# A change to a kernel

A Trainium2 kernel in raw Bass. Each change is traced through the code before it is run; then its result is given, and at the end why.

## The inputs

The reference program's inputs, by name, type and shape:

~~~text
x: float32 [16, 128, 256]
cond_2048: float32 [16, 256]
L0_cond_Wq: float32 [128, 128]
L0_cond_Wo: float32 [128, 128]
L1_cond_ada_w: float32 [256, 1536]
L1_cond_ada_b: float32 [1536]
L1_cond_qkv_w: float32 [256, 6144]
L1_cond_qkv_b: float32 [6144]
L1_cond_out_w: float32 [2048, 256]
L1_cond_out_b: float32 [256]
L1_cond_ffn_w1: float32 [256, 1024]
L1_cond_ffn_b1: float32 [1024]
L1_cond_ffn_w2: float32 [1024, 256]
L1_cond_ffn_b2: float32 [256]
~~~

## The kernel

This version passes the check below. Parts that the changes do not touch are left out, as marked.

~~~python
from contextlib import ExitStack
import concourse.bass as bass
from concourse import mybir
ALU = mybir.AluOpType
ACT = mybir.ActivationFunctionType
F32 = mybir.dt.float32
F32R = mybir.dt.float32r
I32 = mybir.dt.int32
AX_X = mybir.AxisListType.X
P = 128
B, T, DIM = 16, 128, 256
NH, DK = 8, 16
UNITS = B // 2 * 4
NEG = -1e30
H, DH = 16, 128
KT = DIM // P
# ... lines 17 to 19 left out
GB = 4
NG = B // GB
GT = GB * T
# ... lines 23 to 28 left out
SC = DH ** -0.5
# ... lines 30 to 33 left out
C_AQ, C_AK, C_BH, C_RA, C_RB, C_CA, C_CB, C_ID = 0, 1, 2, 3, 4, 5, 6, 8
def wait(eng, sem, value):
    if not isinstance(value, int) or value > 0:
        eng.wait_ge(sem, value)
def build(nc, x, cond, Wq, Wo, ada_w, ada_b, qkv_w, qkv_b, out_w, out_b, ffn_w1, ffn_b1, ffn_w2, ffn_b2, consts, out):
# ... lines 39 to 41 left out
    def sb(ctx, name, shape, dt=F32):
        return ctx.enter_context(nc.sbuf_tensor(name, shape, dt))
    with top:
# ... lines 45 to 58 left out
        psum = [top.enter_context(nc.psum_tensor(f"bank{i}", [P, 512], F32)) for i in range(4)]
# ... lines 60 to 65 left out
        kept = nc.dram_tensor("kept", (B, T, DIM), F32).ap()
        saved, act_x2, dve_x2 = (sem(n) for n in ("saved", "act_x2", "dve_x2"))
        norm2 = Norm(sem, sb, top, "two")
        x2f = sb(top, "x2f", [P, KT, B * T])
# ... lines 70 to 86 left out
        last = nc.scalar.activation(junk(b), X[:, bass.ds(g * GB + b, 1), :].rearrange("p o d -> p (o d)"), ACT.Identity,
                                    accum_out=norm.sums[:, b:b + 1])
# ... lines 89 to 96 left out
        last = nc.scalar.activation(junk(b), X[:, bass.ds(g * GB + b, 1), :].rearrange("p o d -> p (o d)"), ACT.Square,
                                    bias=norm.mean[:, b:b + 1], accum_out=norm.squares[:, b:b + 1])
# ... lines 99 to 117 left out
        last = dve.tensor_scalar(xn[:, b, :], X[:, bass.ds(g * GB + b, 1), :].rearrange("p o d -> p (o d)"),
                                 norm.mean[:, b:b + 1], norm.rst[:, b:b + 1], ALU.add, ALU.mult)
    return last
def first_block(nc, sem, sb, x, cond, Wq, Wo, ada_w, ada_b, qkv_w, qkv_b, out_w, out_b, ffn_b1, ffn_b2,
# ... lines 122 to 124 left out
    with ExitStack() as ctx:
# ... lines 126 to 161 left out
        NGR = UNITS // 4
        def run(eng, step):
            for n in range(-5, 4):
                step(n // 4, n % 4)
            with eng.Fori(1, NGR - 2) as g:
# ... lines 167 to 170 left out
        def unit(g, t, ahead):
            u = g * 4 + t + ahead
            if isinstance(u, int) and not 0 <= u < UNITS:
                return None, None
            return u, (t + ahead) % 4
        def pair(g):
            return not isinstance(g, int) or 0 <= g < NGR
        with nc.Block() as block:
            @block.sync
            def _(sp):
# ... lines 181 to 199 left out
                for dst, src, n in ((adab, ada_b, 12), (ob, out_b, KT), (b1, ffn_b1, MC), (b2, ffn_b2, KT)):
                    sp.dma_start(dst[:, :], src.rearrange("(n p) -> p n", p=P),
# ... lines 202 to 204 left out
                for c in range(W_COLS // CHUNK):
# ... lines 206 to 209 left out
                    if c < QKV_COLS // CHUNK:
                        k, n = divmod(c, 3 * INNER // CHUNK)
                        src = qkv_v[:, k, n * CHUNK:(n + 1) * CHUNK]
                        dst = stage[:, c % 2, :]
                    else:
                        n = c - QKV_COLS // CHUNK
                        src = outw_v[:, n * 4:n * 4 + 4, :]
                        dst = stage[:, c % 2, :].rearrange("p (h n) -> p h n", h=4)
                    if c % 2 == 0 and c // 2 + 1 < NGR:
                        mask(c // 2 + 1)
                    sp.dma_start(dst, src).then_inc(l_st[c % 2], 16)
                    if c % 2 == 1 and c // 2 + 1 < NGR:
                        statics(c // 2 + 1)
            @block.gpsimd
            def _(pool):
# ... lines 225 to 228 left out
                def step(g, t):
                    u, j = unit(g, t, 4)
                    if u is not None:
# ... lines 232 to 238 left out
                    if n is not None:
# ... lines 240 to 245 left out
            def _(pe):
# ... lines 247 to 302 left out
                def step(g, t):
# ... lines 304 to 307 left out
                    if isinstance(g, int) and g == -1 and t >= 2:
                        modulations(t - 2)
                    if u1 is not None:
# ... lines 311 to 321 left out
                    if u2 is not None:
                        wait(pe, pool_st, u2 + 1)
                        scores(u2, j2, 0)
                    if n is not None:
                        if t == 0:
                            wait(pe, act_v, g + 1)
                            wait(pe, act_o, 2 * g)
                            if isinstance(g, int) and g == 0:
# ... lines 330 to 332 left out
                    if u1 is not None:
                        wait(pe, dve_q2, u1 + 1)
                        shifted(u1, j1, 0)
                    if t < 2 and pair(g - 1):
                        wait(pe, act_o, 2 * g + t - 1)
                        if u1 is None:
                            wait(pe, *((dve_x, g - 1), (dve_ctx, 2 * g - 1))[t])
                        for half in range(2):
                            for qt in range(2):
                                last = nc.tensor.transpose(tbank[:, (2 * qt + half) * P:(2 * qt + half + 1) * P],
                                                           oT[:, t, (2 * half + qt) * P:(2 * half + qt + 1) * P], ident)
                        last.then_inc(pe_oT, 1)
                    if t == 2 and pair(g - 1):
                        wait(pe, dve_ctx, 2 * g)
                        for i in range(4):
                            last = nc.tensor.transpose(tbank[:, i * P:(i + 1) * P], ctxs[:, i, :], ident)
                        last.then_inc(pe_ctxT, 1)
                    if t == 3 and pair(g - 1):
                        wait(pe, act_ctxT, g)
                        nc.tensor.matmul(tbank[:, :], wqoT[:, 1, :], ctxT[:, :], start=True,
                                         stop=True).then_inc(pe_out, 1)
                    if u2 is not None:
                        scores(u2, j2, 1)
                    if t == 3 and pair(g + 1):
                        if pair(g - 1):
                            wait(pe, dve_x, g)
                        values(g + 1)
                    if u1 is not None:
                        shifted(u1, j1, 1)
                    if u5 is not None:
                        wait(pe, dve_st, u5)
                        if isinstance(u5, int) and u5 == 4:
                            pe.wait_ge(l_x, 16)
                        nc.tensor.matmul(vbank[:, :].rearrange("p (b d) -> p b d", b=2), wst[:, j5, :],
                                         X[:, bass.ds((g + (t + 5) // 4) * 2, 2), :], start=True,
                                         stop=True).then_inc(pe_proj, 1)
                run(pe, step)
            @block.scalar
            def _(act):
                act.wait_ge(l_cst, 16)
                nc.scalar.copy(identr[:, :], ident).then_inc(act_ident, 1)
                def sums(g, b):
                    wait(act, pe_pv, 4 * g + 4)
                    nc.scalar.copy(oT[:, b, :], O[b][:, :]).then_inc(act_o, 1)
                def step(g, t):
                    n, _ = unit(g, t, 0)
                    u, _ = unit(g, t, 1)
                    u4, _ = unit(g, t, 4)
                    if u4 is not None:
                        wait(act, pe_proj, u4 + 1)
                        nc.scalar.activation(hs[:, :], vbank[:, :], ACT.Identity,
                                             bias=cst[:, C_BH:C_BH + 1]).then_inc(act_h, 1)
                    if t == 0 and pair(g + 1):
                        wait(act, pool_st, 4 * g + 4)
                        wait(act, l_mb, 16 * (g + 2))
                        nc.scalar.activation(R[:, :], mb[:, :], ACT.Identity, bias=cst[:, C_RB:C_RB + 1],
                                             scale=cst[:, C_RA:C_RA + 1])
                        nc.scalar.activation(C[:, :], mb[:, :], ACT.Identity, bias=cst[:, C_CB:C_CB + 1],
                                             scale=cst[:, C_CA:C_CA + 1]).then_inc(act_rc, 1)
                    def exponentials(b):
                        wait(act, pe_st, 2 * u + b + 1)
                        if isinstance(u, int) and u == 0 and b == 0:
                            act.wait_ge(pe_ada, 2)
                        wait(act, pe_pv, u)
                        nc.scalar.activation(pt[:, b, :], ring[:, 2:4, :], ACT.Exp,
                                             scale=DK ** -0.5).then_inc(act_exp, 1)
                    if u is not None:
                        exponentials(0)
                    if t == 2 and pair(g - 1):
                        wait(act, pe_ctxT, g)
                        nc.scalar.copy(ctxT[:, :], tbank[:, :]).then_inc(act_ctxT, 1)
                    if t == 3 and pair(g):
                        sums(g, 0)
                    if n is not None:
                        wait(act, l_st[t // 2], 16 * (g + 1))
                        nc.scalar.copy(w_hi[:, bass.ds(n * 512, 512)],
                                       stage[:, t // 2, t % 2 * 512:t % 2 * 512 + 512]).then_inc(act_hi, 1)
                    if t == 3 and pair(g + 1):
                        wait(act, pe_v, g + 2)
                        if isinstance(g, int) and g == -1:
                            act.wait_ge(pool_set, 1)
                        nc.scalar.copy(V[:, :, :, 0:DK],
# ... lines 415 to 428 stand in the diff
                count = [0]
                def chain(ins):
                    count[0] += 1
                    ins.then_inc(set_done, 1)
                    dve.wait_ge(set_done, count[0])
                dve.wait_ge(pe_wT, 1)
                chain(dve.tensor_copy(wqoT[:, :, :], tbank[:, 0:256].rearrange("p (i n) -> p i n", i=2)))
                dve.tensor_copy(cndT[:, :, :], tbank[:, 256:256 + KT * B].rearrange("p (k n) -> p k n", k=KT)
                                ).then_inc(wT_done, 1)
                dve.wait_ge(pool_set, 1)
                wv = wst[:, :, :].rearrange("p j (s e d) -> p (j s) e d", s=2, d=DK)
                for slot in range(3):
                    last = dve.tensor_copy(wv[:, :, slot, :], wqoT[:, 0, :].rearrange("p (h d) -> p h d", h=NH))
                last.then_inc(wst_done, 1)
                def modulated():
                    dve.wait_ge(pe_ada, 2)
                    dve.wait_ge(l_small, 80)
                    chain(dve.tensor_tensor(ada[:, :, :], O[1][:, 0:12 * B].rearrange("p (m b) -> p m b", m=12),
                                            adab[:, :, None].to_broadcast([P, 12, B]), ALU.add))
                    chain(dve.tensor_scalar(ada[:, 2:4, :], ada[:, 2:4, :], 1.0, None, ALU.add))
                    chain(dve.tensor_scalar(ada[:, 8:10, :], ada[:, 8:10, :], 1.0, None, ALU.add))
                    chain(dve.tensor_tensor(gb1[:, :, :], ada[:, 4:6, :], ob[:, :, None].to_broadcast([P, KT, B]), ALU.mult))
                    chain(dve.tensor_tensor(gb2[:, :, :], ada[:, 10:12, :], b2[:, :, None].to_broadcast([P, KT, B]),
                                            ALU.mult))
                    dve.tensor_scalar(qb_s[:, :], qkvb[:, 0, :], SC, None, ALU.mult).then_inc(ada_done, 1)
                def step(g, t):
                    u, ju = unit(g, t, 1)
                    if u is not None:
                        wait(dve, pe_t, u + 1)
                        dve.tensor_tensor(qst2[:, :], tbank[:, :], qst[:, ju, :].bitcast(F32),
                                          ALU.add).then_inc(dve_q2, 1)
                    u2, _ = unit(g, t, 2)
                    def maxima(b):
                        wait(dve, pe_s, 2 * u2 + b + 1)
                        dst = mcol[:, 2 * b:2 * b + 2, :].rearrange("p q (s r) -> p s q r", s=2)[
                            :, :, :, ROWS_ONE + 1]
                        src = ring[:, 0:2, :].rearrange("p s (q k) -> p s q k", q=2)
                        dve.tensor_reduce(dst, src, AX_X, ALU.max, negate=True).then_inc(dve_max, 1)
                    if u2 is not None:
                        maxima(0)
                    u, ju = unit(g, t, 4)
                    if u is not None:
                        wait(dve, act_h, u + 1)
                        h = hs[:, :].bitcast(F32)
                        dve.scalar_tensor_tensor(qst[:, ju, :], h, cst[:, C_AQ:C_AQ + 1], vbank[:, :],
                                                 ALU.mult, ALU.add)
                        dve.scalar_tensor_tensor(kst[:, ju, :], h, cst[:, C_AK:C_AK + 1], vbank[:, :],
                                                 ALU.mult, ALU.add).then_inc(dve_st, 1)
                    if t < 2 and pair(g - 1):
                        wait(dve, pe_oT, 2 * g + t - 1)
                        ov = tbank[:, :].rearrange("p (h d) -> p h d", d=HP)
                        dve.reciprocal(rin[:, t, :], ov[:, :, DK]).then_inc(dve_rin, 1)
                        wait(dve, dve_rin, 2 * g + t - 1)
                        ctx_v = ctxs[:, 2 * t:2 * t + 2, :].rearrange("p q (f a n) -> p (q f) a n", f=2, a=2)
                        ov_v = ov.rearrange("p (x a e) d -> p x a e d", a=2, e=2)
                        rin_v = rin[:, t, :].rearrange("p (x a e) -> p x a e", a=2, e=2)
                        for a in range(2):
                            last = dve.tensor_tensor(ctx_v[:, :, (a + t) % 2, :].rearrange("p x (e d) -> p x e d", e=2),
                                                     ov_v[:, :, a, :, 0:DK],
                                                     rin_v[:, :, a, :, None].to_broadcast([P, 4, 2, DK]), ALU.mult)
                        last.then_inc(dve_ctx, 1)
                    if t == 3 and pair(g - 1):
                        wait(dve, pe_out, g)
                        xg = X[:, bass.ds(g * 2 - 2, 2), :]
                        dve.tensor_tensor(xg, tbank[:, :].rearrange("p (b d) -> p b d", b=2), xg,
                                          ALU.add).then_inc(dve_x, 1)
                    if u2 is not None:
# ... lines 496 to 504 stand in the diff
    terms = [(w, x, k) for k in ks for w, x in ((w_hi, x_hi), (w_hi, x_lo), (w_lo, x_hi))]
    for i, (w, x, k) in enumerate(terms):
        last = nc.tensor.matmul(bank, w(k), x(k), start=(start and i == 0), stop=(stop and i == len(terms) - 1))
    return last
def attention(nc, sem, sb, kept, saved, norm1, norm2, X, w_hi, w_lo, ada, gb1, qkvb, qb_s, ident,
              banks, ffn_w1, ffn_w2, x2f, act_x2, dve_x2):
    UN = NG * H
    Qb, Kb, Vb, Sb, Tb, Ob = banks[0:6]
    Yb = banks[6:8]
    with ExitStack() as ctx:
        x1f = sb(ctx, "x1f", [P, KT, GT])
        x1h = sb(ctx, "x1h", [P, KT, GT], F32R)
        x1l = sb(ctx, "x1l", [P, KT, GT], F32R)
        Q = sb(ctx, "Q", [P, 2, GT])
        K = sb(ctx, "K", [P, 2, GT])
        V = sb(ctx, "Vv", [P, 2, GB, 2 * DH])
        probs = sb(ctx, "probs", [P, 2, GB, T])
        pT = sb(ctx, "pT", [P, GT])
        oh = sb(ctx, "oh", [P, GT], F32R)
        ol = sb(ctx, "ol", [P, GT], F32R)
        yg = sb(ctx, "yg", [P, KT, GT])
        raw = sb(ctx, "raw", [P, 512])
        xn = yg[:, :, :].rearrange("p k (b d) -> p (k b) d", d=DIM)
        nm = sb(ctx, "nm", [P, 2, GB])
        sums = sb(ctx, "sums", [P, 2, GB])
        rinv = sb(ctx, "rinv", [P, 2, GB])
        (act_x1, dve_x1, pe_q, act_q, pe_k, act_k, pe_vv, dve_v, pe_sc, dve_mx, act_ex, dve_ri, pool_p, pe_pt, dve_pt,
         pe_o, act_oh, dve_ol, pe_y, act_y, dve_y, pe_yt, dve_xa, dve_n1, pe_n1, act_m1, dve_m1, dve_n2, pe_n2,
         act_m2, dve_m2, l_ffn, act_fhi, pool_flo) = (sem(n) for n in (
             "act_x1", "dve_x1", "pe_q", "act_q", "pe_k", "act_k", "pe_vv", "dve_v", "pe_sc", "dve_mx", "act_ex",
             "dve_ri", "pool_p", "pe_pt", "dve_pt", "pe_o", "act_oh", "dve_ol", "pe_y", "act_y", "dve_y", "pe_yt",
             "dve_xa", "dve_n1", "pe_n1", "act_m1", "dve_m1", "dve_n2", "pe_n2", "act_m2", "dve_m2", "l_ffn", "act_fhi",
             "pool_flo"))
        N1, N2 = (8, 9), (13, 14)
        def run(eng, step):
            step(-1, H - 1)
            for h in range(H):
                step(0, h)
            with eng.Fori(1, NG - 1) as g:
                for h in range(H):
                    step(g, h)
            for h in range(H):
                step(NG - 1, h)
            for h in range(4):
                step(NG, h)
        def unit(g, h, ahead):
            u = g * H + h + ahead
            if isinstance(u, int) and not 0 <= u < UN:
                return None
            return u
        def group(g):
            return not isinstance(g, int) or 0 <= g < NG
        with nc.Block() as block:
            @block.sync
            def _(sp):
                sp.dma_start(kept.rearrange("b p d -> p b d"), X[:, :, :]).then_inc(saved, 16)
                w2 = ffn_w2.rearrange("(c p) n -> p c n", p=P)
                for i in range(8):
                    if i:
                        sp.wait_ge(pool_flo, i)
                    k, half = divmod(i, 2)
                    if k < KT:
                        sp.dma_start(raw[:, :], ffn_w1[k * P:(k + 1) * P, half * 512:half * 512 + 512]
                                     ).then_inc(l_ffn, 16)
                    else:
                        c = (i - 2 * KT) * 2
                        sp.dma_start(raw[:, :].rearrange("p (c n) -> p c n", n=DIM), w2[:, c:c + 2, :]
# ... lines 572 to 587 stand in the diff
                        return lambda k: t[:, k * 3 * INNER + part * INNER + hd * DH:
                                           k * 3 * INNER + part * INNER + (hd + 1) * DH]
                    return products(nc, bank[:, :], w(w_hi), w(w_lo), lambda k: x1h[:, k, :], lambda k: x1l[:, k, :],
                                    True, True, range(KT))
                def step(g, h):
                    n, prev, nxt = unit(g, h, 0), unit(g, h, -1), unit(g, h, 1)
                    hn = (h + 1) % H
                    if prev is not None:
                        wait(pe, pool_p, prev + 1)
                        wait(pe, dve_pt, prev)
                        if h in (3, 4) and group(g - 1):
                            wait(pe, dve_xa, 2 * g + h - 4)
                        if h - 1 in N1 and group(g + 1):
                            wait(pe, (act_m1, dve_m1)[h - 1 - N1[0]], g + 2)
                        if h - 1 in N2 and group(g - 1):
                            wait(pe, (act_m2, dve_m2)[h - 1 - N2[0]], g)
                        for b in range(GB):
                            last = nc.tensor.transpose(Tb[:, b * T:(b + 1) * T], probs[:, (h + 1) % 2, b, :], ident)
                        last.then_inc(pe_pt, 1)
                    if n is not None:
                        wait(pe, act_q, n + 1)
                        wait(pe, act_k, n + 1)
                        wait(pe, act_ex, n)
                        for b in range(GB):
                            t = slice(b * T, (b + 1) * T)
                            last = nc.tensor.matmul(Sb[:, t], Q[:, h % 2, t], K[:, h % 2, t], start=True, stop=True)
                        last.then_inc(pe_sc, 1)
                    if nxt is not None:
                        if hn == 0:
                            wait(pe, dve_x1, g + 2)
                        project(Qb, 0, hn).then_inc(pe_q, 1)
                    if prev is not None:
                        wait(pe, dve_pt, prev + 1)
                        wait(pe, dve_v, prev + (2 if h % 2 else 1))
                        wait(pe, dve_ol, prev)
                        for b in range(GB):
                            last = nc.tensor.matmul(Ob[:, b * T:(b + 1) * T],
                                                    V[:, (h - 1) % H // 2 % 2, b, (h + 1) % 2 * DH:
                                                      ((h + 1) % 2 + 1) * DH],
                                                    pT[:, b * T:(b + 1) * T], start=True, stop=True)
                        last.then_inc(pe_o, 1)
                    if h in (2, 3) and group(g - 1):
                        wait(pe, act_y, g)
                        wait(pe, dve_y, g)
                        if h == 3:
                            wait(pe, dve_xa, 2 * g - 1)
                        for b in range(2):
                            for d in range(KT):
                                t0 = (2 * (h - 2) + b) * T
                                last = nc.tensor.transpose(Tb[:, b * DIM + d * P:b * DIM + (d + 1) * P],
                                                           yg[:, d, t0:t0 + T], ident)
                        last.then_inc(pe_yt, 1)
                    if h in N1 and group(g) and group(g + 1):
                        wait(pe, dve_n1, g + 2)
                        normalised(N1[0], h, pe_n1)
                    if h in N2 and group(g) and group(g - 1):
                        wait(pe, dve_n2, g)
                        normalised(N2[0], h, pe_n2)
                    if nxt is not None:
                        project(Kb, 1, hn).then_inc(pe_k, 1)
                        wait(pe, dve_v, nxt)
                        for i in range(2):
                            b = 2 * (hn % 2) + i
                            c0 = 2 * INNER + hn // 2 * 2 * DH
                            last = products(nc, Vb[:, i * 2 * DH:(i + 1) * 2 * DH],
                                            lambda k: x1h[:, k, b * T:(b + 1) * T],
                                            lambda k: x1l[:, k, b * T:(b + 1) * T],
                                            lambda k: w_hi[:, k * 3 * INNER + c0:k * 3 * INNER + c0 + 2 * DH],
                                            lambda k: w_lo[:, k * 3 * INNER + c0:k * 3 * INNER + c0 + 2 * DH],
                                            True, True, range(KT))
                        last.then_inc(pe_vv, 1)
                    if prev is not None:
                        hp = (h - 1) % H
                        wait(pe, dve_ol, prev + 1)
                        if hp == 0:
                            wait(pe, act_y, g)
                            wait(pe, dve_y, g)
                        for d in range(KT):
                            c = QKV_COLS + hp * DIM + d * P
                            last = products(nc, Yb[d][:, :], lambda k: w_hi[:, c:c + P], lambda k: w_lo[:, c:c + P],
                                            lambda k: oh[:, :], lambda k: ol[:, :], hp == 0, hp == H - 1, range(1))
                        last.then_inc(pe_y, 1)
                run(pe, step)
            @block.scalar
            def _(act):
                def modulate(dst, b0, scale, shift, done):
                    for k in range(KT):
                        for b in range(2):
                            last = nc.scalar.activation(dst(k, b), Tb[:, (2 * k + b) * P:(2 * k + b + 1) * P],
                                                        ACT.Identity, bias=ada[:, shift + k, bass.ds(b0 + b, 1)],
                                                        scale=ada[:, scale + k, bass.ds(b0 + b, 1)])
                    last.then_inc(done, 1)
                act.wait_ge(pe_n1, 1)
                modulate(lambda k, b: x1f[:, k, b * T:(b + 1) * T], 0, 2, 0, act_m1)
                def step(g, h):
                    n, prev, nxt = unit(g, h, 0), unit(g, h, -1), unit(g, h, 1)
                    hn = (h + 1) % H
                    if h == H - 1 and group(g + 1):
                        wait(act, pe_vv, H * (g + 1))
                        wait(act, dve_m1, g + 2)
                        nc.scalar.copy(x1h[:, :, :], x1f[:, :, :]).then_inc(act_x1, 1)
                    if h == 1 and group(g - 1):
                        wait(act, pe_y, H * g)
                        for b in range(GB):
                            last = nc.scalar.activation(yg[:, 0, b * T:(b + 1) * T], Yb[0][:, b * T:(b + 1) * T],
                                                        ACT.Identity, bias=gb1[:, 0, bass.ds((g - 1) * GB + b, 1)],
                                                        scale=ada[:, 4, bass.ds((g - 1) * GB + b, 1)])
                        last.then_inc(act_y, 1)
                    if n is not None:
                        wait(act, dve_mx, n + 1)
                        wait(act, pe_pt, n - 1)
                        for b in range(GB):
                            last = nc.scalar.activation(probs[:, h % 2, b, :], Sb[:, b * T:(b + 1) * T], ACT.Exp,
                                                        bias=nm[:, h % 2, b:b + 1],
                                                        accum_out=sums[:, h % 2, b:b + 1])
                        last.then_inc(act_ex, 1)
                    if prev is not None:
                        wait(act, pe_o, prev + 1)
                        nc.scalar.activation(oh[:, :], Ob[:, :], ACT.Identity,
                                             bias=qkvb[:, 2, (h - 1) % H:(h - 1) % H + 1]).then_inc(act_oh, 1)
                    if h == N1[0] and group(g) and group(g + 1):
                        wait(act, pe_n1, 2 * g + 3)
                        wait(act, dve_x1, g + 1)
                        modulate(lambda k, b: x1f[:, k, b * T:(b + 1) * T], (g + 1) * GB, 2, 0, act_m1)
                    if h == N2[0] and group(g) and group(g - 1):
                        wait(act, pe_n2, 2 * g - 1)
                        modulate(lambda k, b: x2f[:, k, bass.ds((g - 1) * GT + b * T, T)],
                                 (g - 1) * GB, 8, 6, act_m2)
                    if isinstance(g, int) and g == NG and h == 0:
                        act.wait_ge(pe_vv, UN)
                        act.wait_ge(dve_m2, NG - 1)
                        nc.scalar.copy(w_hi[:, X2_COL:X2_COL + KT * B * T].rearrange("p (k t) -> p k t", k=KT)[
                            :, :, 0:GT], x2f[:, :, 0:GT]).then_inc(act_x2, 1)
                    if nxt is not None:
                        wait(act, pe_q, nxt + 1)
                        nc.scalar.activation(Q[:, hn % 2, :], Qb[:, :], ACT.Identity, bias=qb_s[:, hn:hn + 1],
                                             scale=SC).then_inc(act_q, 1)
                        wait(act, pe_k, nxt + 1)
                        nc.scalar.activation(K[:, hn % 2, :], Kb[:, :], ACT.Identity,
                                             bias=qkvb[:, 1, hn:hn + 1]).then_inc(act_k, 1)
                    if group(g) and group(g + 1):
                        if h == N1[0] - 4:
                            if group(g - 1):
                                wait(act, pe_yt, 2 * g)
                            row_sums(nc, norm1, X, g + 1, lambda b: xn[:, b, :])
                        if h == N1[0] - 3:
                            row_squares(nc, act, norm1, X, g + 1, lambda b: xn[:, b, :])
                    if group(g) and group(g - 1):
                        if h == N2[0] - 4:
                            wait(act, dve_xa, 2 * g)
                            if group(g + 1):
                                wait(act, pe_n1, 2 * g + 4)
                            row_sums(nc, norm2, X, g - 1, lambda b: xn[:, b, :])
                        if h == N2[0] - 3:
                            row_squares(nc, act, norm2, X, g - 1, lambda b: xn[:, b, :])
                    if isinstance(g, int) and g == NG - 1 and h >= H - 8:
                        i = h - (H - 8)
                        if i == 0:
                            act.wait_ge(pe_vv, UN - 8)
                        act.wait_ge(l_ffn, 16 * (i + 1))
                        c0 = FFN_BLOCKS[i // 2] + i % 2 * 512
                        nc.scalar.copy(w_hi[:, c0:c0 + 512], raw[:, :]).then_inc(act_fhi, 1)
# ... lines 750 to 765 stand in the diff
                    if h == H - 1 and group(g + 1):
                        wait(dve, act_x1, g + 2)
                        dve.tensor_tensor(x1l[:, :, :], x1f[:, :, :],
                                          x1h[:, :, :].bitcast(F32), ALU.subtract).then_inc(dve_x1, 1)
                    if prev is not None:
                        wait(dve, pe_pt, prev + 1)
                        dve.tensor_copy(pT[:, :], Tb[:, :]).then_inc(dve_pt, 1)
                    if h == 1 and group(g - 1):
                        wait(dve, pe_y, H * g)
                        for b in range(GB):
                            last = dve.tensor_scalar(yg[:, 1, b * T:(b + 1) * T], Yb[1][:, b * T:(b + 1) * T],
                                                     ada[:, 5, bass.ds((g - 1) * GB + b, 1)],
                                                     gb1[:, 1, bass.ds((g - 1) * GB + b, 1)], ALU.mult, ALU.add)
                        last.then_inc(dve_y, 1)
                    if n is not None:
                        wait(dve, pe_sc, n + 1)
                        dve.tensor_reduce(nm[:, h % 2, :], Sb[:, :].rearrange("p (b k) -> p b k", b=GB), AX_X,
                                          ALU.max, negate=True).then_inc(dve_mx, 1)
                        wait(dve, act_ex, n + 1)
                        dve.reciprocal(rinv[:, h % 2, :], sums[:, h % 2, :]).then_inc(dve_ri, 1)
                    if prev is not None:
                        wait(dve, act_oh, prev + 1)
                        dve.scalar_tensor_tensor(ol[:, :], Ob[:, :], qkvb[:, 2, (h - 1) % H:(h - 1) % H + 1],
                                                 oh[:, :].bitcast(F32), ALU.add, ALU.subtract).then_inc(dve_ol, 1)
                    if h == N1[1] and group(g) and group(g + 1):
                        wait(dve, pe_n1, 2 * g + 4)
                        modulate(lambda k, b: x1f[:, k, (2 + b) * T:(3 + b) * T], (g + 1) * GB + 2, 2, 0, dve_m1)
                    if h == N2[1] and group(g) and group(g - 1):
                        wait(dve, pe_n2, 2 * g)
                        modulate(lambda k, b: x2f[:, k, bass.ds((g - 1) * GT + (2 + b) * T, T)],
                                 (g - 1) * GB + 2, 8, 6, dve_m2)
                    if h in (2, 3) and group(g - 1):
                        wait(dve, pe_yt, 2 * g + h - 3)
                        if h == 2:
                            dve.wait_ge(saved, 16)
                        xg = X[:, bass.ds((g - 1) * GB + 2 * (h - 2), 2), :]
                        dve.tensor_tensor(xg, Tb[:, :].rearrange("p (b d) -> p b d", b=2), xg,
                                          ALU.add).then_inc(dve_xa, 1)
                    if nxt is not None:
                        wait(dve, pe_vv, nxt + 1)
                        dve.tensor_copy(V[:, hn // 2 % 2, 2 * (hn % 2):2 * (hn % 2) + 2, :],
                                        Vb[:, :].rearrange("p (b d) -> p b d", b=2)).then_inc(dve_v, 1)
                    if group(g) and group(g + 1):
                        if h == N1[0] - 4:
                            row_means(dve, norm1, g + 1)
                        if h == N1[0] - 2:
                            deviations(dve, norm1, g + 1)
                        if h == N1[0] - 1:
                            normal_rows(dve, norm1, xn, X, g + 1).then_inc(dve_n1, 1)
                    if group(g) and group(g - 1):
                        if h == N2[0] - 4:
                            row_means(dve, norm2, g - 1)
                        if h == N2[0] - 2:
                            deviations(dve, norm2, g - 1)
                        if h == N2[0] - 1:
                            normal_rows(dve, norm2, xn, X, g - 1).then_inc(dve_n2, 1)
                    if isinstance(g, int) and g == NG and h == 0:
                        x2 = [w[:, X2_COL:X2_COL + KT * B * T].rearrange("p (k t) -> p k t", k=KT)[:, :, 0:GT]
                              for w in (w_hi, w_lo)]
                        dve.wait_ge(act_x2, 1)
                        dve.tensor_tensor(x2[1], x2f[:, :, 0:GT], x2[0].bitcast(F32),
                                          ALU.subtract).then_inc(dve_x2, 1)
                run(dve, step)
            @block.gpsimd
            def _(pool):
                def step(g, h):
                    n = unit(g, h, 0)
                    if n is not None:
                        wait(pool, dve_ri, n + 1)
                        pool.tensor_tensor(probs[:, h % 2, :, :], probs[:, h % 2, :, :],
                                           rinv[:, h % 2, :, None].to_broadcast([P, GB, T]),
                                           ALU.mult).then_inc(pool_p, 1)
                    if isinstance(g, int) and g == NG - 1 and h >= H - 8:
                        i = h - (H - 8)
                        c0 = FFN_BLOCKS[i // 2] + i % 2 * 512
                        pool.wait_ge(act_fhi, i + 1)
                        pool.tensor_tensor(w_lo[:, c0:c0 + 512], raw[:, :], w_hi[:, c0:c0 + 512].bitcast(F32),
                                           ALU.subtract).then_inc(pool_flo, 1)
                run(pool, step)
def ffn(nc, sem, sb, kept, norm2, x2f, act_x2, dve_x2, X, w_hi, w_lo, ada, gb2, b1, ident, banks, out):
    UN = NG * MC
    Hb, Yb, Tb, Nb = banks[0:2], banks[2:4], banks[4:6], banks[6:8]
    x2 = [w[:, X2_COL:X2_COL + KT * B * T].rearrange("p (k t) -> p k t", k=KT) for w in (w_hi, w_lo)]
    hid = [w[:, HID_COL:HID_COL + 4 * GT].rearrange("p (s t) -> p s t", s=4) for w in (w_hi, w_lo)]
    with ExitStack() as ctx:
# ... lines 851 to 871 left out
        def unit(g, c, ahead):
            u = g * MC + c + ahead
            if isinstance(u, int) and not 0 <= u < UN:
                return None
            return u
        def group(g):
            return not isinstance(g, int) or 0 <= g < NG
        with nc.Block() as block:
            @block.tensor
            def _(pe):
                def step(g, c):
# ... lines 883 to 885 left out
                    if nxt is not None:
# ... lines 887 to 895 left out
                    if m is not None:
# ... lines 897 to 906 left out
                    if c == 1 and group(g - 1):
                        wait(pe, act_y2, g)
                        wait(pe, dve_y2, g)
                        for b in range(GB):
                            for d in range(KT):
                                last = nc.tensor.transpose(
                                    Tb[b // 2][:, b % 2 * DIM + d * P:b % 2 * DIM + (d + 1) * P],
                                    yg[:, d, b * T:(b + 1) * T], ident)
                        last.then_inc(pe_y2t, 1)
                    if isinstance(g, int) and g == 0 and c == 5:
                        pe.wait_ge(dve_n, 1)
                        for b in range(GB):
                            for k in range(KT):
                                last = nc.tensor.transpose(Nb[k][:, b * T:(b + 1) * T], xn[:, b, k * P:(k + 1) * P],
# ... lines 921 to 924 left out
            def _(act):
# ... lines 926 to 928 left out
                def step(g, c):
                    if c == 0 and group(g - 1):
                        wait(act, pe_f2, MC * g)
                        for b in range(GB):
                            last = nc.scalar.activation(yg[:, 0, b * T:(b + 1) * T], Yb[0][:, b * T:(b + 1) * T],
                                                        ACT.Identity, bias=gb2[:, 0, bass.ds((g - 1) * GB + b, 1)],
                                                        scale=ada[:, 10, bass.ds((g - 1) * GB + b, 1)])
                        last.then_inc(act_y2, 1)
                    nxt = unit(g, c, 2)
                    if nxt is not None:
# ... lines 939 to 945 left out
                    if isinstance(g, int) and g == 0 and c == 1:
                        row_sums(nc, norm2, X, NG - 1, lambda b: xn[:, b, :])
                    if isinstance(g, int) and g == 0 and c == 2:
                        row_squares(nc, act, norm2, X, NG - 1, lambda b: xn[:, b, :])
                    if isinstance(g, int) and g == 0 and c == 6:
                        act.wait_ge(pe_n, 1)
                        for b in range(GB):
                            t0 = (NG - 1) * GT + b * T
                            last = nc.scalar.activation(x2f[:, 0, t0:t0 + T], Nb[0][:, b * T:(b + 1) * T],
                                                        ACT.Identity, bias=ada[:, 6, B - GB + b:B - GB + b + 1],
                                                        scale=ada[:, 8, B - GB + b:B - GB + b + 1])
                        last.then_inc(act_m, 1)
                    if c == 3 and group(g + 1) and group(g):
                        if isinstance(g, int) and g + 1 == NG - 1:
# ... lines 960 to 963 left out
            def _(dve):
# ... lines 965 to 969 left out
                def step(g, c):
                    if c == 0 and group(g - 1):
                        wait(dve, pe_f2, MC * g)
                        for b in range(GB):
                            last = dve.tensor_scalar(yg[:, 1, b * T:(b + 1) * T], Yb[1][:, b * T:(b + 1) * T],
# ... lines 975 to 978 left out
                    if nxt is not None:
# ... lines 980 to 983 left out
                    if c == 1 and group(g - 1):
                        wait(dve, pe_y2t, g)
                        for i in range(2):
                            xg = X[:, bass.ds((g - 1) * GB + 2 * i, 2), :]
                            last = dve.tensor_tensor(xg, Tb[i][:, :].rearrange("p (b d) -> p b d", b=2), xg, ALU.add)
# ... lines 989 to 991 left out
                    if isinstance(g, int) and g == 0:
# ... lines 993 to 998 left out
                        if c == 6:
                            dve.wait_ge(pe_n, 1)
                            for b in range(GB):
                                t0 = (NG - 1) * GT + b * T
                                last = dve.tensor_scalar(x2f[:, 1, t0:t0 + T], Nb[1][:, b * T:(b + 1) * T],
# ... lines 1004 to 1034 left out
def kernel(**inputs):
# ... lines 1036 to 1047 left out
    out = nc.dram_tensor("out_dram", (B, T, DIM), F32, kind="ExternalOutput").ap()
# ... lines 1049 to 1051 left out
~~~

## The check

Each version is built for the chip and then run in the instruction-level simulator with its race detector on. The run must end, and the outputs must be finite and agree with the reference within bounds. A version can fail by a data race, a semaphore race, a deadlock, NaN or inf, wrong values, a read of memory that it has not written, or a refusal by the build. The simulator fills memory that was never written with NaN and refuses most reads of bytes that still belong to an earlier tile.

## Change 1, to the kernel above

~~~diff
--- before.py
+++ after.py
@@ -415,14 +415,14 @@
                                        tbank[:, :].rearrange("p (k h d) -> p k h d", k=4, h=NH)).then_inc(act_v, 1)
                     if t == 3 and pair(g):
                         sums(g, 1)
-                    if isinstance(g, int) and g == NGR - 1 and t == 1:
+                    if u is not None:
+                        exponentials(1)
+                    if isinstance(g, int) and g == NGR - 1 and t == 0:
                         act.wait_ge(pool_st, UNITS)
                         act.wait_ge(dve_x, 2)
                         row_sums(nc, norm1, X, 0, lambda b: (R, C)[b // 2][:, b % 2 * DIM:(b % 2 + 1) * DIM])
-                    if isinstance(g, int) and g == NGR - 1 and t == 2:
+                    if isinstance(g, int) and g == NGR - 1 and t == 1:
                         row_squares(nc, act, norm1, X, 0, lambda b: (R, C)[b // 2][:, b % 2 * DIM:(b % 2 + 1) * DIM])
-                    if u is not None:
-                        exponentials(1)
                 run(act, step)
             @block.vector
             def _(dve):
@@ -496,9 +496,9 @@
                         maxima(1)
                     if isinstance(g, int) and g == -1 and t == 3:
                         modulated()
-                    if isinstance(g, int) and g == NGR - 1 and t == 1:
+                    if isinstance(g, int) and g == NGR - 1 and t == 0:
                         row_means(dve, norm1, 0)
-                    if isinstance(g, int) and g == NGR - 1 and t == 3:
+                    if isinstance(g, int) and g == NGR - 1 and t == 2:
                         deviations(dve, norm1, 0)
                 run(dve, step)
 def products(nc, bank, w_hi, w_lo, x_hi, x_lo, start, stop, ks):
@@ -572,16 +572,16 @@
                                      ).then_inc(l_ffn, 16)
             @block.tensor
             def _(pe):
-                def normalised(h0, h, done):
+                def normalised(h0, h, done, bank=Tb):
                     for k in range(KT):
                         for b in range(2):
-                            last = nc.tensor.transpose(Tb[:, (2 * k + b) * P:(2 * k + b + 1) * P],
+                            last = nc.tensor.transpose(bank[:, (2 * k + b) * P:(2 * k + b + 1) * P],
                                                        xn[:, 2 * (h - h0) + b, k * P:(k + 1) * P], ident)
                     last.then_inc(done, 1)
                 pe.wait_ge(dve_n1, 1)
                 normalised(0, 0, pe_n1)
+                normalised(0, 1, pe_n1, Ob)
                 pe.wait_ge(act_m1, 1)
-                normalised(0, 1, pe_n1)
                 pe.wait_ge(dve_m1, 1)
                 def project(bank, part, hd):
                     def w(t):
@@ -750,16 +750,16 @@
                 run(act, step)
             @block.vector
             def _(dve):
-                def modulate(dst, b0, scale, shift, done):
+                def modulate(dst, b0, scale, shift, done, bank=Tb):
                     for k in range(KT):
                         for b in range(2):
-                            last = dve.tensor_scalar(dst(k, b), Tb[:, (2 * k + b) * P:(2 * k + b + 1) * P],
+                            last = dve.tensor_scalar(dst(k, b), bank[:, (2 * k + b) * P:(2 * k + b + 1) * P],
                                                      ada[:, scale + k, bass.ds(b0 + b, 1)],
                                                      ada[:, shift + k, bass.ds(b0 + b, 1)], ALU.mult, ALU.add)
                     last.then_inc(done, 1)
                 normal_rows(dve, norm1, xn, X, 0).then_inc(dve_n1, 1)
                 dve.wait_ge(pe_n1, 2)
-                modulate(lambda k, b: x1f[:, k, (2 + b) * T:(3 + b) * T], 2, 2, 0, dve_m1)
+                modulate(lambda k, b: x1f[:, k, (2 + b) * T:(3 + b) * T], 2, 2, 0, dve_m1, Ob)
                 def step(g, h):
                     n, prev, nxt = unit(g, h, 0), unit(g, h, -1), unit(g, h, 1)
                     hn = (h + 1) % H
~~~

### Trace

1. The diff, hunk by hunk.
 - ACT, first block: `exponentials(1)` moves ahead of the norm work; `row_sums` goes from t == 1 to t == 0 and `row_squares` from t == 2 to t == 1, at g == NGR - 1. Buffers: `R`, `C`, `X`, `norm1`, `pt`, `ring`.
 - DVE, first block: `row_means` goes from t == 1 to t == 0, `deviations` from t == 3 to t == 2.
 - PE, attention: `normalised` takes a `bank`. The second prologue call writes `Ob` instead of `Tb`, and moves ahead of `pe.wait_ge(act_m1, 1)`.
 - DVE, attention: `modulate` takes a `bank`; the prologue call reads `Ob`.

2. Numbers for hunk 1. UNITS = 16 // 2 * 4 = 32 and NGR = 8, so the moved work sits at g = 7. `row_sums` at (7, 0) keeps both waits, `pool_st` ≥ 32 and `dve_x` ≥ 2. Pool handles unit g*4 + t + 4, which is 31 at (6, 3), so its last `pool_st` does not belong to a step later than ACT's (7, 0). ACT's `act_h` for unit 31 is issued at (6, 3), and DVE's `dve_st` for it at (6, 3). `dve_x` 2 comes from DVE at g = 2, t = 3. Both waits can be met.

3. Can ACT and DVE block each other at (7, 0)? ACT's u is 29: `exponentials(1)` waits `pe_st` 60 and `pe_pv` 29. PE gives `pe_st` 60 by `shifted(u1, j1, 1)` late in its step (7, 0), if u1 is 29 as the `dve_q2` pairing with DVE's `unit(g, t, 1)` suggests. That PE step needs `dve_q2` 30 and the maxima, both placed before `row_means` in DVE's step. It also needs `act_o` 14 and `act_v` 8, both issued by ACT at (6, 3). DVE then stops in `row_means` for the sums, which ACT issues right after `exponentials(1)`. No cycle appears. At (7, 1) ACT's `row_squares` follows the means of (7, 0), and `deviations` at (7, 2) follows the squares of (7, 1). The offsets between these are as they were.

4. Junk rows in `R` and `C`. ACT's own rewrite of them needs `pair(g + 1)`, false at g = 7, so the last mask write is at (6, 0). Pool's use of the masks is behind `pool_st` 32. `X` batches 0 to 3 were last written by DVE at g = 1 and g = 2, behind `dve_x` 2. Hunk 1 closes here. The bodies of the norm helpers' waits are left out.

5. Is `Ob` free in the attention prologue? `Ob` is `banks[5]`, one full fp32 bank, and four 128-column transposes fill 512 columns, which fits. Its next writer is PE at step (0, 1), where `wait(pe, dve_ol, prev)` has prev = 0 and is skipped. DVE's prologue read is still closed by `pe.wait_ge(dve_m1, 1)` ahead of the loop. `Tb` is read by ACT while PE writes `Ob`; these are different banks, so no PSUM collision. `pe_n1` still reaches 2 by two increments from one engine in order, and DVE's `pe_n1` ≥ 2 covers the `Ob` transposes.

6. Which orders went with the moved wait? Before, PE ran the first `normalised`, then `act_m1` ≥ 1, then the second `normalised`, which gave `pe_n1` 2. DVE waits for 2, modulates, and gives `dve_m1` 1. So `dve_m1` ≥ 1 implied that ACT's modulate had completed. Now `pe_n1` 2 needs only `dve_n1`, and `dve_m1` says nothing of `act_m1`.

7. Who relied on that? ACT's prologue is `act.wait_ge(pe_n1, 1)`, then `modulate(lambda k, b: x1f[:, k, b * T:(b + 1) * T], 0, 2, 0, act_m1)`, which writes x1f columns 0 to 255 of each k. Then `run` calls step(-1, 15): h == H - 1 and `group(0)` holds. `wait(act, pe_vv, H * (g + 1))` has value 0 and is skipped. `wait(act, dve_m1, g + 2)` waits for 1. Then comes `nc.scalar.copy(x1h[:, :, :], x1f[:, :, :])`, which reads all 512 columns, the 256 just written by ACT among them. Nothing on ACT waits for `act_m1`; only PE does, and PE's wait now gates only the projections and the rest of PE's loop.

8. Does ACT's own queue order close it? The Trainium skill calls ScalarE's queue strict FIFO, which is issue order. Its VectorE page reports that a same-engine read-after-write without a semaphore reads stale data, also for a ScalarE accumulator output used as the next op's scale operand, and says AWS's compiler treats such an edge as needing a semaphore. The kernel agrees: `chain` waits on DVE's own `set_done`, and `wait(dve, dve_rin, 2 * g + t - 1)` guards DVE's own reciprocal. So the write and the read of x1f on ACT have no completion edge.

9. A middle trip for comparison. At h = 9 PE executes `wait(pe, (act_m1, dve_m1)[h - 1 - N1[0]], g + 2)` with `act_m1`, then `normalised` for h = 9, whose `pe_n1` 2g + 4 gates DVE's `dve_m1`. There the chain through PE holds, so ACT's copy at h = 15 is ordered. Only the prologue lost it. The last group writes no new x1f.

10. Remaining reader of those bytes: DVE's `x1l` subtraction waits `act_x1` ≥ 1, raised by the copy. That increment vouches for the copy and not, by any semaphore edge, for the modulate in front of it, so the same gap extends there. DVE's own x1f columns reach it through `dve_m1`, ACT, `act_x1`, which is closed.

11. Weighing. The moved norm work and the use of `Ob` as a bank are sound on the printed lines. The fault is the lost transitive edge: ACT's copy of x1f may start before ACT's own modulate has landed. The missing edge is present on every schedule, so a race detector should report it in the attention prologue, before any output is compared. The doubt is whether the detector counts read-after-write within one engine; the explicit self-waits in the code point to yes. The forecast is a data race on x1f.

Verdict before the run: it fails with a data race (chance of passing: 14 in 100).

### Result

The version failed with a data race.

~~~text
RaceCondition: Single-core race (core 0)
READ(x1f) without proper synchronization with prior op WRITE(x1f) which is Activation instruction #187, but this READ is only synchronized with Activation instructions through #186.
Prior Instruction I-4408 : ACT Activation wait:S[pe_n1]>=1 out=[dt.float32@x1f_set:[[1024, 128], [1, 128]]] in=[dt.float32@ring_set:[[2048, 128], [1, 128]], dt.float32@ada_set:[[192, 128], [1, 1]], dt.float32@ada_set+32:[[192, 128], [1, 1]], 0] func=ActivationFunctionType.Identity 
Current Instruction I-4413 : ACT TensorCopy wait:S[dve_m1]>=1 out=[dt.float32r@x1h_set:[[1024, 128], [1, 1024]]] in=[dt.float32@x1f_set:[[1024, 128], [1, 1024]]]  update:S[act_x1]++1
~~~

## Trying a fix

Steps 6 to 8 found this fault: I-4408 (#187) is a prologue `modulate` activation writing `x1f`, and I-4413 is the `x1h` copy, which waits only for `dve_m1` ≥ 1. ACT needs its own completion edge, `act_m1` ≥ 1, because PE's wait no longer stands before `pe_n1` 2.

~~~diff
--- before.py
+++ after.py
@@ -680,4 +680,5 @@
                 act.wait_ge(pe_n1, 1)
                 modulate(lambda k, b: x1f[:, k, b * T:(b + 1) * T], 0, 2, 0, act_m1)
+                act.wait_ge(act_m1, 1)
                 def step(g, h):
                     n, prev, nxt = unit(g, h, 0), unit(g, h, -1), unit(g, h, 1)
~~~

The new wait counts the increment on the last of the four prologue activations, so the copy, and through `act_x1` the `x1l` subtraction, follow all of them. It cannot block: its increment needs only `pe_n1` 1, and the next `act_m1` increment is ACT's own, issued later. Later groups keep their chain through PE. The remaining risk is an order hidden behind this race: the second `pe_n1` increment now follows only the first on PE, without ACT's wait between them. Chance of passing: 90 in 100.

The patched version passed the check.

The run confirms that ACT's own completion wait closes the race, and the check found no other fault behind it; nothing was run on a chip. The patch cures the fault with one edge that the copy needs, and keeps the whole change, the second bank and PE's early transposes included. It gives up only ACT's freedom to reach the copy before its modulate completes. The moved norm work was not tested alone.

## Why change 1 failed

The deciding rule, from the message, is that program order on ACT does not order a read after a write. Before the change, PE's `act_m1` wait ahead of the second `normalised` supplied the edge.

Harm on a chip is unsettled. The Trainium skill measures stale same-engine reads on VectorE and for a ScalarE accumulator output used as scale. Here the last modulate activation and the copy have only semaphore waits between them on ACT.

The trace in hindsight. The forecast was right, by the right cause. Steps 6 and 7 decided it. One side claim does not hold: step 10 says that `act_x1` does not vouch for the modulate in front of the copy. The kernel puts one increment on the last of several activations to cover them all, as step 6 itself assumes for `act_m1`, and the message counts an engine's instructions as synchronized "through" a number, so DVE's wait on `act_x1` covers the earlier modulate. Only ACT's own copy lacked the edge.

The result settles the doubt in step 11: the detector does count a read after a write within one engine. The second `pe_n1` increment, which may now come before ACT's wait for 1, is safe, since it is ordered after the increment that the wait counted. Step 3 took PE's u1 as 29 from the pairing with DVE, and step 4 rested on norm helpers that are left out; neither bears on the failure, and the patched version passed with the moved norm work as the change has it.

To carry over. When work is moved ahead of a semaphore wait, list every later access that inherited its order through that wait, accesses on the writer's own engine included.
